# First-layer bias moved from TensorE to GpSimd for all but the last chunk, and the last chunk's evacuation and store split in two

A Trainium2 kernel in raw Bass, reviewed for correctness before it was run.

## The reference

~~~python
import numpy as np
import jax
import jax.numpy as jnp
def _softmax(x, axis=-1):
    return jax.nn.softmax(x, axis=axis)
def _gelu(x):
    return jax.nn.gelu(x, approximate=True)
def _silu(x):
    return jax.nn.silu(x)
def _sigmoid(x):
    return jax.nn.sigmoid(x)
def _layernorm(x, axis=-1, eps=1e-05):
    m = jnp.mean(x, axis=axis, keepdims=True)
    v = jnp.var(x, axis=axis, keepdims=True)
    return (x - m) / jnp.sqrt(v + eps)
def _scatter_add(tgt, idx, src, axis=0):
    return tgt.at[idx].add(src)
def _segment_sum(src, seg, n):
    return jax.ops.segment_sum(src, seg, n)
kernel_name = 'mk_gnn_ffn_d1_gnn_r8_bc4454'
def setup_inputs(seed: int=0):
    np.random.seed(seed)
    _w = jnp.asarray
    def _rec_inputs():
        import jax
        import jax.numpy as jnp
        _gk = jax.random.key(seed)
        x = -0.0003713 + 1 * jax.random.normal(jax.random.fold_in(_gk, 1), (6250, 256), jnp.float32)
        src = jax.random.randint(jax.random.fold_in(_gk, 2), (200000,), 0, 6250, jnp.int32)
        dst = jax.random.randint(jax.random.fold_in(_gk, 3), (200000,), 0, 6250, jnp.int32)
        _o = jnp.argsort(dst, stable=True)
        src = src[_o]
        dst = dst[_o]
        return (x, src, dst)
    x, src, dst = _rec_inputs()
    def _L0_gnn_setup():
        import jax, jax.numpy as jnp
        import numpy as np
        N, C, E = (6250, 256, 100000)
        EPS = 1e-05
        def batch_norm(x, gamma, beta):
            mu = jnp.mean(x, axis=0)
            var = jnp.mean((x - mu) ** 2, axis=0)
            return (x - mu) * jax.lax.rsqrt(var + EPS) * gamma + beta
        key = jax.random.key(seed)
        ks = jax.random.split(key, 12)
        s1 = 1.0 / np.sqrt(C)
        sg = 1.0 / np.sqrt(2 * C)
        s2 = 1.0 / np.sqrt(2 * C)
        return {'x': jax.random.normal(ks[0], (N, C), dtype=jnp.float32), 'edge_index': jax.random.randint(ks[1], (2, E), 0, N, dtype=jnp.int64), 'w1': jax.random.uniform(ks[2], (256, C), jnp.float32, -s1, s1), 'b1': jax.random.uniform(ks[3], (256,), jnp.float32, -s1, s1), 'g1': jnp.ones((256,), jnp.float32), 'bt1': jnp.zeros((256,), jnp.float32), 'wg': jax.random.uniform(ks[4], (512, 512), jnp.float32, -sg, sg), 'bg': jax.random.uniform(ks[5], (512,), jnp.float32, -sg, sg), 'gg': jnp.ones((512,), jnp.float32), 'btg': jnp.zeros((512,), jnp.float32), 'w2': jax.random.uniform(ks[6], (C, 512), jnp.float32, -s2, s2), 'b2': jax.random.uniform(ks[7], (C,), jnp.float32, -s2, s2), 'g2': jnp.ones((C,), jnp.float32), 'bt2': jnp.zeros((C,), jnp.float32)}
    _L0_gnn_all = _L0_gnn_setup()
    _L0_gnn_in = {k: v for k, v in _L0_gnn_all.items() if k in ('w1', 'b1', 'g1', 'bt1', 'wg', 'bg', 'gg', 'btg', 'w2', 'b2', 'g2', 'bt2')}
    del _L0_gnn_all
    def _L0_ffn_setup():
        import jax, jax.numpy as jnp
        import numpy as np
        BN_EPS = 0.001
        def _bn(h, g, b, m, v):
            return g * (h - m) * jax.lax.rsqrt(v + BN_EPS) + b
        key = jax.random.key(seed)
        ks = jax.random.split(key, 8)
        B, F, Df = (256, 64, 256)
        E, H, D = (8, 256, 256)
        s1 = 1.0 / np.sqrt(Df)
        s2 = 1.0 / np.sqrt(H)
        return {'x': jax.random.normal(ks[0], (B, F, Df), jnp.float32), 'Wr': jax.random.normal(ks[1], (Df, E), jnp.float32) * s1, 'br': jnp.zeros((E,), jnp.float32), 'W1': jax.random.normal(ks[2], (E, Df, H), jnp.float32) * s1, 'b1': jnp.zeros((E, H), jnp.float32), 'g1': jnp.ones((E, H), jnp.float32), 'be1': jnp.zeros((E, H), jnp.float32), 'm1': jnp.zeros((E, H), jnp.float32), 'v1': jnp.ones((E, H), jnp.float32), 'W2': jax.random.normal(ks[3], (E, H, H), jnp.float32) * s2, 'b2': jnp.zeros((E, H), jnp.float32), 'g2': jnp.ones((E, H), jnp.float32), 'be2': jnp.zeros((E, H), jnp.float32), 'm2': jnp.zeros((E, H), jnp.float32), 'v2': jnp.ones((E, H), jnp.float32), 'Wo': jax.random.normal(ks[4], (E, H, D), jnp.float32) * s2, 'bo': jnp.zeros((E, D), jnp.float32)}
    _L0_ffn_all = _L0_ffn_setup()
    _L0_ffn_in = {k: v for k, v in _L0_ffn_all.items() if k in ('Wr', 'br', 'W1', 'b1', 'g1', 'be1', 'm1', 'v1', 'W2', 'b2', 'g2', 'be2', 'm2', 'v2', 'Wo', 'bo')}
    del _L0_ffn_all
    return {'x': x, 'src': src, 'dst': dst, 'L0_gnn_w1': _L0_gnn_in['w1'], 'L0_gnn_b1': _L0_gnn_in['b1'], 'L0_gnn_g1': _L0_gnn_in['g1'], 'L0_gnn_bt1': _L0_gnn_in['bt1'], 'L0_gnn_wg': _L0_gnn_in['wg'], 'L0_gnn_bg': _L0_gnn_in['bg'], 'L0_gnn_gg': _L0_gnn_in['gg'], 'L0_gnn_btg': _L0_gnn_in['btg'], 'L0_gnn_w2': _L0_gnn_in['w2'], 'L0_gnn_b2': _L0_gnn_in['b2'], 'L0_gnn_g2': _L0_gnn_in['g2'], 'L0_gnn_bt2': _L0_gnn_in['bt2'], 'L0_ffn_Wr': _L0_ffn_in['Wr'], 'L0_ffn_br': _L0_ffn_in['br'], 'L0_ffn_W1': _L0_ffn_in['W1'], 'L0_ffn_b1': _L0_ffn_in['b1'], 'L0_ffn_g1': _L0_ffn_in['g1'], 'L0_ffn_be1': _L0_ffn_in['be1'], 'L0_ffn_m1': _L0_ffn_in['m1'], 'L0_ffn_v1': _L0_ffn_in['v1'], 'L0_ffn_W2': _L0_ffn_in['W2'], 'L0_ffn_b2': _L0_ffn_in['b2'], 'L0_ffn_g2': _L0_ffn_in['g2'], 'L0_ffn_be2': _L0_ffn_in['be2'], 'L0_ffn_m2': _L0_ffn_in['m2'], 'L0_ffn_v2': _L0_ffn_in['v2'], 'L0_ffn_Wo': _L0_ffn_in['Wo'], 'L0_ffn_bo': _L0_ffn_in['bo']}
def reference(x, src, dst, L0_gnn_w1, L0_gnn_b1, L0_gnn_g1, L0_gnn_bt1, L0_gnn_wg, L0_gnn_bg, L0_gnn_gg, L0_gnn_btg, L0_gnn_w2, L0_gnn_b2, L0_gnn_g2, L0_gnn_bt2, L0_ffn_Wr, L0_ffn_br, L0_ffn_W1, L0_ffn_b1, L0_ffn_g1, L0_ffn_be1, L0_ffn_m1, L0_ffn_v1, L0_ffn_W2, L0_ffn_b2, L0_ffn_g2, L0_ffn_be2, L0_ffn_m2, L0_ffn_v2, L0_ffn_Wo, L0_ffn_bo):
    import jax
    import jax.numpy as jnp
    def _L0_gnn_ref(x, edge_index, w1, b1, g1, bt1, wg, bg, gg, btg, w2, b2, g2, bt2):
        import jax, jax.numpy as jnp
        import numpy as np
        N, C, E = (6250, 256, 100000)
        EPS = 1e-05
        def batch_norm(x, gamma, beta):
            mu = jnp.mean(x, axis=0)
            var = jnp.mean((x - mu) ** 2, axis=0)
            return (x - mu) * jax.lax.rsqrt(var + EPS) * gamma + beta
        res = x
        h = batch_norm(x @ w1.T + b1, g1, bt1)
        src, dst = (edge_index[0], edge_index[1])
        diff = h[src] - h[dst]
        m = jax.ops.segment_max(diff, dst, num_segments=N)
        m = jnp.where(jnp.isfinite(m), m, 0.0)
        hg = jnp.concatenate([h, m], axis=-1)
        hg = jax.nn.gelu(batch_norm(hg @ wg.T + bg, gg, btg))
        out = batch_norm(hg @ w2.T + b2, g2, bt2) + res
        return out
    def _L0_ffn_ref(x, Wr, br, W1, b1, g1, be1, m1, v1, W2, b2, g2, be2, m2, v2, Wo, bo):
        import jax, jax.numpy as jnp
        import numpy as np
        BN_EPS = 0.001
        def _bn(h, g, b, m, v):
            return g * (h - m) * jax.lax.rsqrt(v + BN_EPS) + b
        feat = jnp.mean(x, axis=0)
        w = jax.nn.softmax(feat @ Wr + br, axis=-1)
        h = jnp.einsum('bfd,edh->bfeh', x, W1) + b1
        h = jax.nn.relu(_bn(h, g1, be1, m1, v1))
        h = jnp.einsum('bfeh,ehk->bfek', h, W2) + b2
        h = jax.nn.relu(_bn(h, g2, be2, m2, v2))
        y = jnp.einsum('bfeh,ehd->bfed', h, Wo) + bo
        return jnp.einsum('bfed,fe->bfd', y, w)
    edge_index = jnp.stack([src, dst])
    x = x + _L0_gnn_ref(_layernorm(x, axis=-1), edge_index, L0_gnn_w1, L0_gnn_b1, L0_gnn_g1, L0_gnn_bt1, L0_gnn_wg, L0_gnn_bg, L0_gnn_gg, L0_gnn_btg, L0_gnn_w2, L0_gnn_b2, L0_gnn_g2, L0_gnn_bt2)
    x = x + _L0_ffn_ref(_layernorm(x, axis=-1)[None], L0_ffn_Wr, L0_ffn_br, L0_ffn_W1, L0_ffn_b1, L0_ffn_g1, L0_ffn_be1, L0_ffn_m1, L0_ffn_v1, L0_ffn_W2, L0_ffn_b2, L0_ffn_g2, L0_ffn_be2, L0_ffn_m2, L0_ffn_v2, L0_ffn_Wo, L0_ffn_bo)[0]
    return x
_drawn_inputs = setup_inputs
def setup_inputs(seed=0):
    import zlib
    import numpy as np
    out = dict(_drawn_inputs(seed))
    spreads = {'L0_gnn_g1': (1.0, 0.2),
     'L0_gnn_bt1': (0.0, 0.8),
     'L0_gnn_gg': (1.0, 0.2),
     'L0_gnn_btg': (0.0, 0.1),
     'L0_gnn_g2': (1.0, 0.2),
     'L0_gnn_bt2': (0.0, 0.1),
     'L0_ffn_br': (0.0, 0.518),
     'L0_ffn_b1': (0.0, 0.694),
     'L0_ffn_g1': (1.0, 0.6),
     'L0_ffn_be1': (0.0, 0.707),
     'L0_ffn_m1': (0.0, 0.691),
     'L0_ffn_v1': (1.0, 0.6),
     'L0_ffn_b2': (0.0, 0.495),
     'L0_ffn_g2': (1.0, 0.6),
     'L0_ffn_be2': (0.0, 0.519),
     'L0_ffn_m2': (0.0, 0.513),
     'L0_ffn_v2': (1.0, 0.6),
     'L0_ffn_bo': (0.0, 0.371)}
    factors = {'L0_gnn_b1': 8.0, 'L0_gnn_bg': 8.0, 'L0_gnn_b2': 8.0}
    for name, (base, spread) in spreads.items():
        noise = np.random.default_rng([zlib.crc32(name.encode()), seed]).standard_normal(out[name].shape)
        drawn = base * np.exp(spread * noise) if base else spread * noise
        out[name] = jnp.asarray(drawn.astype(out[name].dtype))
    for name, factor in factors.items():
        out[name] = (out[name] * factor).astype(out[name].dtype)
    return out
~~~

## The kernel before

This version passed the check below.

Parts that the change does not touch are left out, as marked.

~~~python
from contextlib import ExitStack
import numpy as np
import concourse.bass as bass
from concourse import mybir
F32 = mybir.dt.float32
F32R = mybir.dt.float32r
BF16 = mybir.dt.bfloat16
I32 = mybir.dt.int32
ALU = mybir.AluOpType
ACT = mybir.ActivationFunctionType
AXX = mybir.AxisListType.X
P = 128
N = 6250
C = 256
KC = C // P
E = 200000
NE = 8
NT = -(-N // P)
TPC = 7
NCH = NT // TPC
CW = TPC * P
NP = NT * P
TAIL = N - (NT - 1) * P
CUT = 512
PIECES = ((0, CUT), (CUT, CW - CUT))
LASTP = ((0, CUT), (CUT, CW - CUT - (NP - N)))
HW = CW // 2
NG = 7
GS = (8, 8, 6, 6, 6, 6, 6)
GO = tuple(sum(GS[:g]) for g in range(NG + 1))
STEPS = GO[NG]
ROUNDS = 34
WIN = ROUNDS * STEPS
NPE = 4
PSLOT = STEPS - NPE
PG = ROUNDS - 2
PK = PG
SLOTS = 7
BYACT = 4
LEAD = 21
HOTS = 2 * SLOTS
DESCS = 4096
BD = (1, 3, 4, 6)
BA = ((0, 2), (5,))
RAWB = (1, 7)
IDB = 6
GM = 4
LASTW = E - (P - 1) * WIN
Q = WIN // 4
FIRSTG, BLOCKG = 3 * NG, 4
LOOKS = BLOCKG * NT
EARLY = 2 * NE + 5
NZ = 6
QUARTER = (0, 1, 3, 4)
PIECEW = 256
EPS = 1e-5
BN_EPS = 0.001
NEG = -1.0e37
SLOT = 32
KSTACK = 2 * SLOT + NE
FAR = 8191
EW = 3 * KC * C
PW = EW // 2
STEPN = NE * (NT // TPC)
assert NCH * TPC == NT and WIN * P >= E and (P - 1) * WIN < E and 4 * Q == WIN and PG * NPE == P and SLOTS * NG == NT
assert all(n % 2 == 0 for n in GS) and PSLOT % 2 == 0
assert BLOCKG == 4 and FIRSTG + LOOKS == NG * (PK - 1) and PK % 2 == 0 and PK >= 2 * NE
class Plan:
    def __init__(self, nc):
        self.nc = nc
        self.base = -(-nc.sbuf_base // 64) * 64
        self.top = nc.sbuf_usable_end
    def region(self, *names_sizes):
        at, out = self.base, {}
        for name, size in names_sizes:
            out[name] = at
            at += -(-size // 64) * 64
            assert at <= self.top, (name, at, self.top)
        return out, at
    def at(self, name, shape, dtype, offset):
        return self.nc.alloc_sbuf_tensor_at(name, shape, dtype, offset=offset)
def build(nc, io):
    ctx = ExitStack()
    with ctx:
        plan = Plan(nc)
        spare = []
        def sem(name):
            return spare.pop() if spare else ctx.enter_context(nc.semaphore(name))
        def wait(eng, s, value):
            eng.wait_ge(s, value)
        res_d = nc.dram_tensor("res_d", (NP, C), F32, kind="Internal").ap()
        runs = nc.dram_tensor("runs", (N + P * WIN, C), F32, kind="Internal").ap()
        wsp = nc.dram_tensor("wsp", (NE, P, 2 * EW), F32, kind="Internal").ap()
        srcT_d = nc.dram_tensor("srcT_d", (PG, NPE * P), F32, kind="Internal").ap()
        MAT = KC * NP * 4
# ... lines 96 to 133 left out
        ps = ctx.enter_context(nc.psum_tensor("ps", [P, 8, 512], F32))
        def banks(b, n):
            return ps[:, b:b + n, :].rearrange("p b n -> p (b n)")
        def newton(dve, var, eps, sd, rs, t):
# ... lines 138 to 188 left out
        def z_lo(c):
            return zhl[:, c, 1, :, :]
        def z_all(c):
            return zf[:, c, 1, :, :]
        def high_place(c):
# ... lines 194 to 214 left out
        next_i = plan.at("next_i", [P, 1], I32, p2["next"])
        iota = plan.at("iota_i", [P, P], I32, places["part_hi"])
        ones = plan.at("ones", [P, P], F32, p2["ones"])
        cnt = plan.at("cnt", [P, 6, NT], F32, p2["cnt"])
        zr = plan.at("zr", [P, P], BF16, p2["zr"])
        rowi = plan.at("rowi", [1, 2 * P], I32, places["zT"] + STEPS * C * 4 + 512 * 4)
        rowf = plan.at("rowf", [1, 2 * P], F32, places["oh"] + 4 * KC * CUT * 4)
        assert 2 * P <= PIECEW and 4 * KC * CUT * 4 + 2 * P * 4 <= HOTS * NPE * P * 4
        node_i = plan.at("node_i", [P, NT], I32, p2["node"])
        nodef = plan.at("nodef", [P, NT], F32, p2["nodef"])
        nodeneg = plan.at("nodeneg", [P, NT], F32, p2["nodeneg"])
        dst_i = plan.at("dst_i", [P, WIN], I32, places["oh"])
        assert WIN * 4 <= SLOTS * NPE * P * 4 and WIN * 4 <= KC * NPE * P * 4 + PW * 4
        rowg = plan.at("rowg", [P, C], F32, high_place(6) + 3 * KC * C * 4)
        b1r = plan.at("b1r", [P, C], F32, places["oh"] + 6272)
        b1h = plan.at("b1h", [P, C], F32R, places["oh"] + 6272 + C * 4)
        bb = plan.at("bb", [P, C], F32R, places["oh"] + 6272 + 2 * C * 4)
        one2 = plan.at("one2", [P, P], F32R, places["oh"] + 6272 + 3 * C * 4)
        assert 6272 >= WIN * 4 and 6272 + 3 * C * 4 + P * 4 <= SLOTS * NPE * P * 4
        first_len = fine[:, 500:501]
        dst0 = fine[:, 501:502]
        dstz = fine[:, 502:503]
        dstn = fine[:, 503:504]
        s_x = [sem(f"s_x{c}") for c in range(NCH)]
        s_vec, s_w1, s_rg, s_rb, s_dst = sem("s_vec"), sem("s_w1"), sem("s_rg"), sem("s_rb"), sem("s_dst")
        s_zero, s_idn, s_w1s, s_wh, s_wl, s_bb, s_sgn = (sem("s_" + k) for k in "zero idn w1s wh wl bb sgn".split())
        s_mv, s_sd, s_rs, s_h0, s_T, s_hi, s_lo = (sem("s_" + k) for k in "mv sd rs h0 T hi lo".split())
        s_Z, s_z, s_xr, s_store = sem("s_Z"), sem("s_z"), sem("s_xr"), sem("s_store")
        s_bnd, s_src = sem("s_bnd"), sem("s_src")
        s_bnv, s_bsd = sem("s_bnv"), sem("s_bsd")
        s_h0p = sem("s_h0p")
        HEAD_ONLY = s_x + [s_h0p, s_vec, s_w1, s_rg, s_rb, s_zero, s_idn, s_w1s, s_wh, s_wl, s_bb, s_sgn, s_mv, s_sd, s_rs, s_h0, s_T, s_hi, s_lo,
                           s_Z, s_z, s_xr, s_store]
        mv1 = fine[:, 0:14].rearrange("p (t n) -> p t n", n=2)
        sd1, rs1, t1_ = fine[:, 14:21], fine[:, 21:28], fine[:, 28:35]
        st1 = fine[:, 40:82].rearrange("p (t n) -> p t n", n=6)
        nm1 = fine[:, 480:487]
        bmv = fine[:, 90:98].rearrange("p (t n) -> p t n", n=2)
        bsd, brs, bt = fine[:, 100:104], fine[:, 104:108], fine[:, 108:112]
        def bn_moments(dve, blocks, s_var):
            for m in range(blocks):
                dve.bn_aggr(bmv[:, m, :], bnst[:, m, :, :].rearrange("p a b -> p (a b)"))
            dve.drain()
            dve.sem_inc(s_var, 1)
        def bn_affine(dve, blocks, gamma, beta, a, c, s_sqrt, nth):
            dve.wait_ge(s_sqrt, nth)
            newton(dve, bmv[:, 0:blocks, 1], EPS, bsd[:, 0:blocks], brs[:, 0:blocks], bt[:, 0:blocks])
            dve.tensor_tensor(a, brs[:, 0:blocks], gamma, ALU.mult)
            dve.drain()
            dve.tensor_tensor(bt[:, 0:blocks], bmv[:, 0:blocks, 0], a, ALU.mult)
            dve.drain()
            dve.tensor_tensor(c, beta, bt[:, 0:blocks], ALU.subtract)
            dve.drain()
        def bn_vectors(dve, blocks, gamma, beta, a, c, s_var, s_sqrt, nth):
            bn_moments(dve, blocks, s_var)
            bn_affine(dve, blocks, gamma, beta, a, c, s_sqrt, nth)
        def bn_sqrt(act, blocks, s_var, s_sqrt, nth):
            act.wait_ge(s_var, nth)
            act.activation(bsd[:, 0:blocks], bmv[:, 0:blocks, 1], ACT.Sqrt, bias=dv("eps")).then_inc(s_sqrt, 1)
        def rows(dram, c, last):
            return dram[bass.ds(c * CW, CW), :].rearrange("(t p) n -> p t n", p=P)
        with nc.Block() as block:
            @block.sync
            def _(sp):
                sp.dma_start(x_all[:, 0:TPC, :], rows(io["x"], 0, False)).then_inc(s_x[0], 16)
                sp.dma_start(w1r[:], io["w1T"]).then_inc(s_w1, 16)
                sp.dma_start(rowg[:], io["rows"][0:1, :].rearrange("a n -> (a n)").partition_broadcast(P)).then_inc(s_rg, 16)
                sp.dma_start(x_all[:, TPC:2 * TPC, :], rows(io["x"], 1, False)).then_inc(s_x[1], 16)
                sp.dma_start(b1r[:], io["rows"][1:2, :].rearrange("a n -> (a n)").partition_broadcast(P)).then_inc(s_rb, 16)
                sp.dma_start(vecs[:, 0:nvec], io["vecs"]).then_inc(s_vec, 16)
                for c in range(2, NCH - 1):
                    sp.dma_start(x_all[:, c * TPC:(c + 1) * TPC, :], rows(io["x"], c, False)).then_inc(s_x[c], 16)
                a = (NCH - 1) * CW
                sp.wait_ge(s_zero, 1)
                sp.dma_start(x_all[:, NT - TPC:NT - 1, :],
                             io["x"][a:a + (TPC - 1) * P, :].rearrange("(t p) n -> p t n", p=P)).then_inc(s_x[NCH - 1], 16)
                sp.dma_start(x_all[0:TAIL, NT - 1, :], io["x"][N - TAIL:N, :]).then_inc(s_x[NCH - 1], 16)
                for c in range(NCH):
                    sp.wait_ge(s_h0, c + 1)
                    sp.wait_ge(s_h0p, c + 1)
                    if c == 0:
                        sp.wait_ge(s_xr, 1)
                    sp.dma_start(rows(res_d, c, False), x_all[:, c * TPC:(c + 1) * TPC, :]).then_inc(s_store, 16)
                    sp.wait_ge(s_z, c + 1)
                    if c < NCH - 1:
                        sp.dma_start(rows(runs, c, False), z_all(c)).then_inc(s_store, 16)
                    else:
                        sp.dma_start(runs[a:a + (TPC - 1) * P, :].rearrange("(t p) n -> p t n", p=P),
                                     z_all(c)[:, 0:TPC - 1, :]).then_inc(s_store, 16)
                        sp.dma_start(runs[N - TAIL:N, :], z_all(c)[0:TAIL, TPC - 1, :]).then_inc(s_store, 16)
                sp.wait_ge(s_store, 16 * (2 * NCH + 1))
            @block.gpsimd
            def _(pool):
                pool.memset(ident[:], 0.0)
                pool.memset(src_i[:], 0)
                pool.memset(dst_i[:], FAR)
                pool.memset(next_i[:], FAR)
                pool.drain()
                pool.affine_select(out=ident[:], in_=ident[:], compare_op=ALU.not_equal, fill=1.0, base=0,
                                   pattern=[[-1, P]], channel_multiplier=1).then_inc(s_idn, 1)
                pool.memset(ones[:], 1.0).then_inc(s_idn, 1)
                def apply(c):
                    pool.wait_ge(s_rs, c + 1)
                    for t in range(BYACT, TPC):
                        r = pool.tensor_scalar(h0_of(c)[:, t, :], tile_of(x_all, c, t), rs1[:, t:t + 1], nm1[:, t:t + 1], ALU.mult, ALU.add)
                    r.then_inc(s_h0p, 1)
                apply(0)
                windows(pool, dst_i, io["dst"], s_dst)
                with nc.allow_non_contiguous_dma(reason="127 single elements, once"):
                    pool.dma_start(next_i[0:P - 1, :], bass.AP(io["dst"].tensor, WIN, [[WIN, P - 1], [1, 1]])).then_inc(s_dst, 16)
                windows(pool, src_i, io["src"], s_src)
                apply(1)
                pool.wait_ge(s_h0, 1)
                pool.wait_ge(s_h0p, 1)
                pool.tensor_tensor(x_all[:, 0:TPC, :], x_all[:, 0:TPC, :], h0c[:], ALU.add).then_inc(s_xr, 1)
                for c in range(2, NCH):
                    apply(c)
                pool.memset(zr[:], 0.0)
                pool.iota(iota[:], pattern=[[1, P]], base=0, channel_multiplier=0)
                pool.iota(node_i[:], pattern=[[P, NT]], base=0, channel_multiplier=1)
                pool.wait_ge(s_src, 48)
            @block.scalar
            def _(act):
                def root(c):
                    act.wait_ge(s_mv, c + 1)
                    act.activation(sd1, mv1[:, :, 1], ACT.Sqrt, bias=dv("eps")).then_inc(s_sd, 1)
                def apply(c):
                    act.wait_ge(s_rs, c + 1)
                    layer_apply(act, h0_of(c), x_all, c).then_inc(s_h0, 1)
                def hi(c):
                    act.wait_ge(s_T, c + 1)
                    act.activation(h0h[c % 2][:], psk(), ACT.Copy).then_inc(s_hi, 1)
                def z_out(c):
                    act.wait_ge(s_Z, c + 1)
                    act.activation(z_all(c).rearrange("p t n -> p (t n)"), banks(4, 4)[:, 0:TPC * C], ACT.Copy).then_inc(s_z, 1)
                root(0)
                apply(0)
                act.wait_ge(s_w1s, 1)
                act.activation(w1h[:], w1r[:], ACT.Copy).then_inc(s_wh, 1)
                root(1)
                hi(0)
                apply(1)
                root(2)
                hi(1)
                apply(2)
                root(3)
                for c in range(NCH):
                    z_out(c)
                    if c + 2 < NCH:
                        hi(c + 2)
                    if c + 3 < NCH:
                        apply(c + 3)
                    if c + 4 < NCH:
                        root(c + 4)
            @block.vector
            def _(dve):
                dve.memset(x_all[96:P, NT - 1, :], 0.0).then_inc(s_zero, 1)
                dve.memset(dv("eps"), EPS)
                dve.memset(dv("epsb"), BN_EPS)
                dve.drain()
                def measure(c):
                    dve.wait_ge(s_x[c], 32 if c == NCH - 1 else 16)
                    layer_stats(dve, x_all, c, s_mv)
                def norm(c):
                    dve.wait_ge(s_sd, c + 1)
                    if c:
                        dve.wait_ge(s_h0, c)
                        dve.wait_ge(s_h0p, c)
                    newton(dve, mv1[:, :, 1], EPS, sd1, rs1, t1_)
                    dve.scalar_tensor_tensor(out=nm1, in0=mv1[:, :, 0], scalar=-1.0, in1=rs1, op0=ALU.mult, op1=ALU.mult)
                    dve.drain()
                    dve.sem_inc(s_rs, 1)
                def low(c):
                    dve.wait_ge(s_hi, c + 1)
                    dve.tensor_tensor(h0l[c % 2][:], psk(), h0h[c % 2][:].bitcast(F32), ALU.subtract).then_inc(s_lo, 1)
                def penalties():
                    dve.wait_ge(s_dst, 64)
# ... lines 392 to 411 left out
                norm(0)
                dve.wait_ge(s_rg, 16)
                dve.tensor_scalar(rowg[:], rowg[:], 0.0, None, ALU.is_ge)
                dve.drain()
                dve.tensor_scalar(rowg[:], rowg[:], 2.0, -1.0, ALU.mult, ALU.add)
                dve.drain()
                dve.wait_ge(s_w1, 16)
                dve.tensor_tensor(w1r[:], w1r[:], rowg[:].unsqueeze(1).to_broadcast([P, KC, C]), ALU.mult)
                dve.drain()
                dve.sem_inc(s_w1s, 1)
                measure(1)
                dve.wait_ge(s_rb, 16)
                dve.wait_ge(s_idn, 2)
                dve.tensor_tensor(b1r[:], b1r[:], rowg[:], ALU.mult)
                norm(1)
                dve.tensor_copy(one2[:], ones[:])
                dve.tensor_copy(b1h[:], b1r[:])
                dve.tensor_scalar(bb[:], b1r[:], ident[:, 0:1], None, ALU.mult)
                dve.wait_ge(s_wh, 1)
                dve.tensor_tensor(w1l[:], w1r[:], w1h[:].bitcast(F32), ALU.subtract).then_inc(s_wl, 1)
                dve.drain()
                dve.tensor_tensor(bb[SLOT:SLOT + 1, :], b1r[SLOT:SLOT + 1, :], b1h[SLOT:SLOT + 1, :].bitcast(F32), ALU.subtract).then_inc(s_bb, 1)
                low(0)
                measure(2)
                norm(2)
                measure(3)
                low(1)
                dve.wait_ge(s_vec, 16)
                dve.tensor_scalar(dv("sgn"), vec("g1"), 0.0, None, ALU.is_ge)
                dve.drain()
                dve.tensor_scalar(dv("sgn"), dv("sgn"), 2.0, -1.0, ALU.mult, ALU.add)
                dve.drain()
                dve.tensor_tensor(dv("tmp")[:, 0:2], dv("sgn"), vec("g1"), ALU.mult)
                for c in range(NCH - 2):
                    if c + 3 < NCH:
                        norm(c + 3)
                    if c + 4 < NCH:
                        measure(c + 4)
                    low(c + 2)
                penalties()
                bounds()
                table(tabl, P - 1)
                table(tabh, FAR + 1 - P)
            @block.tensor
            def _(pe):
                pe.wait_ge(s_idn, 1)
                def turn(c):
                    pe.wait_ge(s_h0, c + 1)
                    pe.wait_ge(s_h0p, c + 1)
                    if c:
                        pe.wait_ge(s_lo, c)
                    for t in range(TPC):
                        for k in range(KC):
                            r = pe.transpose(banks(2 * k, 2)[:, t * P:(t + 1) * P], h0_of(c)[:, t, k * P:(k + 1) * P], ident[:])
                    r.then_inc(s_T, 1)
                def mm(c):
                    pe.wait_ge(s_lo, c + 1)
                    if c:
                        pe.wait_ge(s_z, c)
                    for t in range(TPC):
                        o, cols = banks(4, 4)[:, t * C:(t + 1) * C], slice(t * P, (t + 1) * P)
                        pe.matmul(o, one2[:], bb[:], start=True, stop=False)
                        r = three(pe, o, [((h0h[c % 2][:, k, cols], h0l[c % 2][:, k, cols]), (w1h[:, k, :], w1l[:, k, :])) for k in range(KC)],
                                  False, True)
                    r.then_inc(s_Z, 1)
                turn(0)
                turn(1)
                pe.wait_ge(s_wl, 1)
                pe.wait_ge(s_bb, 1)
                for c in range(NCH):
                    mm(c)
                    if c + 2 < NCH:
                        turn(c + 2)
        oh = plan.at("oh", [P, HOTS, NPE * P], F32R, places["oh"])
        ids = plan.at("ids", [P, 2, NPE * P], F32, p2["ids"])
        srcf = plan.at("srcf", [P, PG * NPE], F32, places["part_hi"] + P * 4)
        part = plan.at("part", [P, PW], F32, places["part"])
        assert places["part_hi"] == places["part"] + PW * 4 and 2 * PW * 4 >= 3 * 512 * 4
        assert places["zT"] + STEPS * C * 4 + 512 * 4 + PIECEW * 4 <= places["gT"]
        wah = plan.at("wah", [P, KC, 512], F32R, places["part"])
        wa_at = (places["zT"] + STEPS * C * 4, places["part"] + KC * 512 * 4)
        war = [plan.at(f"war{k}", [P, 512], F32, at) for k, at in enumerate(wa_at)]
        wal = [plan.at(f"wal{k}", [P, 512], F32R, at) for k, at in enumerate(wa_at)]
        wbq = plan.at("wbq", [P, PIECEW], F32, places["zT"] + STEPS * C * 4 + 512 * 4)
        part_hi = plan.at("part_hi", [P, PW], F32R, places["part_hi"])
        srcTs = plan.at("srcTs", [P, P], F32, places["part"])
        ahead = plan.at("ahead", [P, P], F32, p2["ids"])
        wrap = plan.at("wrap", [P, P], F32, p2["ids"] + P * 4)
        accT = plan.at("accT", [P, KC, NPE * P], F32, places["acc"])
        zs_at = (places["oh"], p2["tab"], places["oh"] + 2 * KC * CUT * 4)
        assert zs_at[2] + 2 * KC * CUT * 4 <= places["part"] and zs_at[1] + 2 * KC * CUT * 4 <= p2["ids"]
        zs = [plan.at(f"zs{j}", [P, 2, KC, CUT], F32R, at) for j, at in enumerate(zs_at)]
        w = sub(places["oh"], ("tailT", KC * P * 4), ("scan", KC * P * 4), ("fix", C * 4), ("rowx", 3 * P * 4))
        tailT = plan.at("tailT", [P, KC, P], F32, w["tailT"])
# ... lines 506 to 508 left out
        fixi = plan.at("fixi", [P, 1], I32, p2["fixi"])
        s_g = [sem(f"s_g{k}") for k in range(NG)]
        s_st = [sem(f"s_st{k}") for k in range(NG)]
        s_ids, s_ch, s_cp, s_from, s_sel, s_win, s_half, s_count, s_sums, s_prev, s_ends = (sem("s_" + k) for k in "ids ch cp from sel win half count sums prev ends".split())
        s_accS, s_back = sem("s_accS"), sem("s_back")
# ... lines 514 to 519 left out
        NPIECE = 2 * NCH
        ND, NA = NG * len(BD), NG * len(BA)
# ... lines 522 to 541 left out
        with nc.Block() as block:
# ... lines 543 to 555 left out
            def _(act):
                def picks_out(i):
                    two = (4, 2)[i % 2]
                    act.wait_ge(s_acc0, i + 1)
                    act.activation(accT[:].rearrange("p k n -> p (k n)"), banks(two, 2), ACT.Copy).then_inc(s_accS, 1)
                def result(i):
                    two = (4, 2)[(i - 1) % 2]
                    act.wait_ge(s_st[NG - 1], 16 * i)
                    act.wait_ge(s_ch, STEPS * i + 1)
                    act.wait_ge(s_back, i)
                    act.activation(ring[:, PSLOT:STEPS, :].rearrange("p s n -> p (s n)"), banks(two, 2), ACT.Copy).then_inc(s_pe, 1)
                def distance(i, h, g, v):
                    if v == BA[0][0]:
# ... lines 569 to 571 left out
                def one_hots(i, g, j):
                    wait(act, s_ab, NA * i + len(BA) * g + j + 1)
                    slots = slice(hot(i, g, BA[j][0]), hot(i, g, BA[j][-1]) + 1, max(1, BA[j][-1] - BA[j][0]))
                    act.activation(oh[:, slots, :], oh[:, slots, :].bitcast(F32), ACT.Relu, bias=ones[:, 0:1], scale=-1.0).then_inc(s_oha, 1)
                def raw(i, k):
                    if not by_bank(i, k) or k >= GO[NG]:
                        return
                    J = pair(i, k // 2)
                    if k in GO:
                        act.wait_ge(s_g[GO.index(k)], gathered(i, GO.index(k)))
                    if J >= 2:
                        i0, p0 = divmod(J - 2, PSLOT // 2)
                        act.wait_ge(s_ch, STEPS * (i0 + 1) + 2 * p0 + 2)
                    act.activation(ps[:, RAWB[J % 2], :], ring[:, k:k + 2, :].rearrange("p s n -> p (s n)"), ACT.Copy).then_inc(s_cp, 1)
                def high(i):
                    wait(act, s_part, 16 * i + 16)
                    act.activation(part_hi[:], part[:], ACT.Copy).then_inc(s_xh, 1)
                def late_high():
                    act.wait_ge(s_wd, 4)
# ... lines 591 to 606 left out
                def numbers(i, h):
                    wait(act, s_ids, 16 * i + 16)
                    act.activation(ps[:, IDB, :], ids[:, bass.ds(h, 1), :].rearrange("p a n -> p (a n)"), ACT.Copy).then_inc(s_idp, 1)
                def body(i, h, piece):
                    if i:
# ... lines 612 to 625 left out
                act.wait_ge(s_srcT, 1)
                act.activation(srcTs[:], ps[:, 6, 0:P], ACT.Copy).then_inc(s_srcS, 1)
                for c in range(NCH):
                    act.activation(z_hi(c), z_all(c), ACT.Copy).then_inc(s_zh, 1)
                bn_sqrt(act, KC, s_bnv, s_bsd, 1)
                act.activation(dv("fsd"), vecs[:, off["v1"][0]:off["v1"][0] + 32], ACT.Sqrt, bias=dv("epsb")).then_inc(s_fsd, 1)
                act.wait_ge(s_bnd, 1)
                numbers(0, 0)
# ... lines 634 to 641 left out
                def sums(n, m):
                    c, a, w = piece_of(n)
                    act.wait_ge(s_A, GM * n + m + 1)
                    act.activation(gT[:, c, m, a:a + w], ps[:, 4 + m, 0:w], ACT.Identity, bias=dv("bgx", m)).then_inc(s_aev, 1)
                picks_out(PK - 1)
                result(PK)
# ... lines 648 to 712 left out
            def _(dve):
                def chain(i, k):
                    banked = by_bank(i, k)
                    row = ring[:, k, :]
                    if banked:
                        J = pair(i, k // 2)
# ... lines 719 to 768 left out
                def row_low(c):
                    dve.wait_ge(s_zh, c + 1)
                    dve.tensor_tensor(z_lo(c), z_all(c), z_hi(c).bitcast(F32), ALU.subtract).then_inc(s_zl, 1)
                def z_stats(c, last):
                    for m in range(KC):
# ... lines 774 to 894 left out
            def _(pe):
                def look(q):
                    n = q - FIRSTG - 1
                    if 0 <= n < LOOKS:
# ... lines 899 to 906 left out
                        pe.matmul(ps[:, 0, 0:Q + 1], sel[:, t % 2, :], tabh[:, b, :], start=True, stop=False)
                        pe.matmul(ps[:, 0, 0:Q + 1], sel[:, t % 2, :], tabl[:, b, :], start=False, stop=True).then_inc(s_win, 1)
                def late_shift():
                    pe.wait_ge(s_wa, 32)
# ... lines 911 to 913 left out
                def edges_before():
                    pe.wait_ge(s_sums, 1)
                    pe.matmul(ps[:, 0, 0:NT], ahead[:], cnt[:, 2, :], start=True, stop=False)
                    pe.matmul(ps[:, 0, 0:NT], wrap[:], cnt[:, 3, :], start=False, stop=True).then_inc(s_prev, 1)
                def turn_back(i):
                    two = (4, 2)[i % 2]
# ... lines 920 to 925 left out
                def picked(i):
# ... lines 927 to 929 left out
                    for g in range(0, NG):
                        if i == 0:
                            wait(pe, s_zl, g + 1)
                        for v in range(SLOTS):
# ... lines 934 to 937 left out
                            else:
                                wait(pe, s_oha, NA * i + len(BA) * g + (1 if v in BA[0] else 2))
                            for k in range(KC):
                                cols = slice(k * P, (k + 1) * P)
# ... lines 942 to 982 left out
                def sums(n, m):
# ... lines 984 to 989 left out
                    three(pe, ps[:, 4 + m, 0:w],
                          [((wah[:, k, cols], wal[k][:, cols]), (zs[n % 3][:, 0, k, 0:w], zs[n % 3][:, 1, k, 0:w])) for k in range(KC)],
                          True, True).then_inc(s_A, 1)
                pe.wait_ge(s_ch, STEPS * (PK - 1))
                columns(0, 0)
# ... lines 995 to 1008 left out
        with nc.Block() as block:
# ... lines 1010 to 1044 left out
            def _(pool):
                pool.indirect_dma_start(fix[:], None, runs, bass.IndirectOffsetOnAxis(ap=fixi[:], axis=0)).then_inc(s_fg, 16)
                pool.wait_ge(s_p2d, 1)
                pool.indirect_dma_start(runs, bass.IndirectOffsetOnAxis(ap=fixi[:], axis=0), fix[:], None).then_inc(s_fx, 16)
                pool.wait_ge(s_fx, 16)
        q = sub(places["ring"], ("w2h", 4 * C * 4), ("w2l", 4 * C * 4), ("wbh", KC * 512 * 4), ("wbl", KC * 512 * 4),
# ... lines 1051 to 1063 left out
        with nc.Block() as block:
# ... lines 1065 to 1081 left out
            def _(act):
                act.wait_ge(s_wb, 16)
                act.activation(wbh[:], wbr[:], ACT.Copy).then_inc(s_wbh, 1)
                act.wait_ge(s_w2, 16)
                act.activation(w2h[:], w2r[:], ACT.Copy).then_inc(s_w2h, 1)
                for c in range(NCH):
                    for b, (a, w) in enumerate(PIECES):
# ... lines 1089 to 1095 left out
            def _(dve):
# ... lines 1097 to 1108 left out
                def g_out(c, m):
                    dve.wait_ge(s_G, 2 * (GM * c + m) + 2)
                    gs = gT[:, c, m, :]
                    dve.tensor_tensor(gs, banks(4 + 2 * (m % 2), 2)[:, 0:CW], gs, ALU.add).then_inc(s_gev, 1)
                def stats(c, m):
                    for b, (a, w) in enumerate(PIECES):
# ... lines 1115 to 1149 left out
            def _(pe):
# ... lines 1151 to 1157 left out
                def sums(c, m):
                    pe.wait_ge(s_gev, GM * c + m + 1)
                    cols = slice(m * P, (m + 1) * P)
                    for b, (a, w) in enumerate(PIECES):
                        if m == 0:
                            pe.wait_ge(s_ml, 2 * c + b + 1)
                        three(pe, ps[:, 4 + 2 * (m % 2) + b, 0:w],
                              [((wbh[:, k, cols], wbl[:, k, cols]), (mh[:, c % 2, k, a:a + w], ml[:, c % 2, k, a:a + w])) for k in range(KC)],
                              True, True).then_inc(s_G, 1)
                turn(0)
                pe.wait_ge(s_wbl, 1)
# ... lines 1169 to 1185 left out
        NH = 2 * NCH
        fw = plan.at("fw", [P, 3, 2, 3, KC, C], F32R, free0 + MAT)
        y = plan.at("y", [P, 3, TPC, C], F32, free0 + MAT + 3 * 2 * EW * 4)
        s_res = [ctx.enter_context(nc.semaphore(f"s5_res{k}")) for k in range(3)]
        s_fw = [ctx.enter_context(nc.semaphore(f"s6_fw{k}")) for k in range(3)]
        def residual(sp, c):
            sp.dma_start(y[:, c % 3, :, :], rows(res_d, c, False)).then_inc(s_res[c % 3], 16)
        def weights(sp, n):
            sp.dma_start(fw[:, n % 3, :, :, :, :].rearrange("p a j k n -> p (a j k n)").bitcast(F32), wsp[n % NE]).then_inc(s_fw[n % 3], 16)
        assert MAT % 64 == 0 and 3 * 2 * EW * 4 % 64 == 0 and 3 * 2 * EW * 4 + TPC * C * 4 <= 4 * GM * CW * 4
        with nc.Block() as block:
# ... lines 1197 to 1206 left out
            def _(act):
# ... lines 1208 to 1213 left out
                for n in range(1, NH):
# ... lines 1215 to 1219 left out
                    act.wait_ge(s_O, n + 1)
                    act.activation(uh[:, n % 2, 0:2, :], u[:, n % 2, 0:2, :], ACT.Copy).then_inc(s_uh, 1)
                bn_sqrt(act, KC, s_bnv, s_bsd, 3)
            @block.gpsimd
# ... lines 1224 to 1317 left out
        s_rx = [ctx.enter_context(nc.semaphore(f"s5_rx{k}")) for k in range(3)]
        s_out = [sem(f"s6_out{k}") for k in range(3)]
        BHALF = ((0, 4), (4, TPC))
        LAST = NCH - 1
        PAIRS = ((0, 2), (2, 4), (4, 6), (6, 7))
        NPAIR = len(PAIRS)
# ... lines 1324 to 1329 left out
        with nc.Block() as block:
            @block.sync
            def _(sp):
                sp.dma_start(wr[:], io["Wr"]).then_inc(s_wr, 16)
                sp.wait_ge(s_z, 1)
                sp.dma_start(br[0:NE, :], io["br"]).then_inc(s_wr, 16)
                sp.dma_start(bo[:].rearrange("p e n -> p (e n)"), io["bo"].rearrange("e n -> (e n)").partition_broadcast(P)).then_inc(s_bo, 16)
                residual(sp, 1)
                residual(sp, 2)
                for n in range(STEPN):
                    c, e = divmod(n, NE)
                    if c < LAST and e == NE - 1:
                        sp.wait_ge(s_acc, TPC * (n + 1))
                        sp.dma_start(rows(io["out"], c, False), y[:, c % 3, :, :]).then_inc(s_out[c % 3], 16)
                    if n + 3 < STEPN:
                        sp.wait_ge(s_l3, NPAIR * (n + 1))
# ... lines 1346 to 1360 left out
            def _(pool):
                pool.memset(br[:], 0.0).then_inc(s_z, 1)
                for c in range(1, NCH):
                    pool.wait_ge(s_res[c % 3], 16 * (c // 3 + 1))
                    if c < NCH - 1:
                        pool.dma_start(y[:, c % 3, :, :], rows(io["x"], c, False), accum_op=ALU.add).then_inc(s_rx[c % 3], 16)
                    else:
                        a = c * CW
# ... lines 1369 to 1374 left out
            def _(act):
# ... lines 1376 to 1385 left out
                def first_root(h):
                    t0, t1 = BHALF[h]
                    act.wait_ge(s_mv2, h + 1)
                    act.activation(sd1[:, t0:t1], mv1[:, t0:t1, 1], ACT.Sqrt, bias=dv("eps")).then_inc(s_sd2, 1)
                def first_hi(h):
                    t0, t1 = BHALF[h]
                    act.wait_ge(s_N, h + 1)
                    act.activation(hnh[:, 0, :, t0 * P:t1 * P], ps[:, first_bank(h):first_bank(h) + 2, 0:(t1 - t0) * P], ACT.Copy).then_inc(s_nh, 1)
                def root(c):
                    act.wait_ge(s_mv2, c + 2)
                    act.activation(sd1, mv1[:, :, 1], ACT.Sqrt, bias=dv("eps")).then_inc(s_sd2, 1)
                def norm_hi(c, h):
                    t0, t1 = BHALF[h]
                    act.wait_ge(s_N, 2 * c + h + 1)
                    act.activation(hnh[:, c % 2, :, t0 * P:t1 * P], ps[:, 6:8, 0:(t1 - t0) * P], ACT.Copy).then_inc(s_nh, 1)
                def logits_out(c):
                    act.wait_ge(s_L, c + 1)
                    act.activation(lgT[:], banks(6, 2)[0:2 * NE, 0:CW], ACT.Identity, bias=br[:]).then_inc(s_lg, 1)
                def exponent(c):
                    act.wait_ge(s_sub, c + 1)
                    act.activation(wv[:, c % 2, :], wv[:, c % 2, :], ACT.Exp).then_inc(s_exp, 1)
                def evac(l, layer, e, hi):
                    sc, bi = (("fs1", "fc1"), ("fs2", "fc2"))[layer]
                    for m in range(KC):
                        act.wait_ge(s_mm, 2 * l + m + 1)
                        if l:
                            act.wait_ge(s_hl6, 2 * l + m - 1)
                        act.activation(av[:, m, :], block_banks(m), ACT.Relu, bias=dv(bi, 2 * e + m), scale=dv(sc, 2 * e + m)).then_inc(s_ev, 1)
                        act.drain()
                        act.activation(hi[:, m, :], av[:, m, :], ACT.Copy).then_inc(s_ev, 1)
                for h in range(2):
                    first_v(h)
# ... lines 1418 to 1421 left out
                act.wait_ge(s_wr, 32)
                act.activation(wrh, wr[:], ACT.Copy).then_inc(s_wrh, 1)
                v_in(1)
                evac(0, 0, 0, h1h)
# ... lines 1426 to 1447 left out
            def _(dve):
# ... lines 1449 to 1455 left out
                def first_x(h):
                    t0, t1 = BHALF[h]
                    yh = y[:, 0, t0:t1, :].rearrange("p t n -> p (t n)")
                    dve.wait_ge(s_V, h + 1)
                    dve.tensor_tensor(yh, banks(first_bank(h), 2)[:, 0:(t1 - t0) * C], yh, ALU.add).then_inc(s_x1, 1)
                    dve.drain()
                def first_stats(h):
# ... lines 1463 to 1508 left out
                def logits_in(c):
# ... lines 1510 to 1514 left out
                    dve.drain()
                    dve.tensor_tensor(w3(c), w3(c), mx[:, 0, :].unsqueeze(2).to_broadcast([P, TPC, NE]), ALU.subtract).then_inc(s_sub, 1)
                def softmax(c):
                    dve.wait_ge(s_exp, c + 1)
# ... lines 1519 to 1521 left out
                    dve.drain()
                    dve.tensor_tensor(w3(c), w3(c), mx[:, 1, :].unsqueeze(2).to_broadcast([P, TPC, NE]), ALU.mult).then_inc(s_w, 1)
                    dve.drain()
                def biased(n, t):
# ... lines 1526 to 1727 left out
VECS = [("b1", 2), ("g1", 2), ("bt1", 2), ("bg", 4), ("gg", 4), ("btg", 4), ("b2", 2), ("g2", 2), ("bt2", 2),
        ("fb1", 16), ("fg1", 16), ("fbe1", 16), ("fm1", 16), ("v1", 16), ("v2", 16), ("fb2", 16), ("fg2", 16), ("fbe2", 16), ("fm2", 16)]
def kernel(**inputs):
# ... lines 1731 to 1751 left out
    io = {k: nc.dram_tensor("in_" + k, v.shape, I32 if v.dtype.kind == "i" else F32, kind="ExternalInput").ap() for k, v in data.items()}
    io["out"] = nc.dram_tensor("out", (N, C), F32, kind="ExternalOutput").ap()
# ... lines 1754 to 1757 left out
~~~

## The change

The head of the kernel computes the sign-adjusted first linear layer chunk by chunk. For the first six chunks the bias matmul is dropped, and GpSimd instead adds the broadcast row `b1r` to the evacuated chunk before it is stored. The last chunk keeps its bias matmul, so no extra GpSimd step sits at the tail. It is evacuated and stored in two parts, four tiles and then three, so that the first store overlaps the remaining matmuls.

~~~diff
--- before.py
+++ after.py
@@ -49,8 +49,9 @@
 Q = WIN // 4
 FIRSTG, BLOCKG = 3 * NG, 4
 LOOKS = BLOCKG * NT
 EARLY = 2 * NE + 5
+EARLYT = 4
 NZ = 6
 QUARTER = (0, 1, 3, 4)
 PIECEW = 256
 EPS = 1e-5
@@ -241,10 +242,10 @@
         s_mv, s_sd, s_rs, s_h0, s_T, s_hi, s_lo = (sem("s_" + k) for k in "mv sd rs h0 T hi lo".split())
         s_Z, s_z, s_xr, s_store = sem("s_Z"), sem("s_z"), sem("s_xr"), sem("s_store")
         s_bnd, s_src = sem("s_bnd"), sem("s_src")
         s_bnv, s_bsd = sem("s_bnv"), sem("s_bsd")
-        s_h0p = sem("s_h0p")
-        HEAD_ONLY = s_x + [s_h0p, s_vec, s_w1, s_rg, s_rb, s_zero, s_idn, s_w1s, s_wh, s_wl, s_bb, s_sgn, s_mv, s_sd, s_rs, s_h0, s_T, s_hi, s_lo,
+        s_h0p, s_zb = sem("s_h0p"), sem("s_zb")
+        HEAD_ONLY = s_x + [s_h0p, s_zb, s_vec, s_w1, s_rg, s_rb, s_zero, s_idn, s_w1s, s_wh, s_wl, s_bb, s_sgn, s_mv, s_sd, s_rs, s_h0, s_T, s_hi, s_lo,
                            s_Z, s_z, s_xr, s_store]
         mv1 = fine[:, 0:14].rearrange("p (t n) -> p t n", n=2)
         sd1, rs1, t1_ = fine[:, 14:21], fine[:, 21:28], fine[:, 28:35]
         st1 = fine[:, 40:82].rearrange("p (t n) -> p t n", n=6)
@@ -294,16 +295,20 @@
                     sp.wait_ge(s_h0p, c + 1)
                     if c == 0:
                         sp.wait_ge(s_xr, 1)
                     sp.dma_start(rows(res_d, c, False), x_all[:, c * TPC:(c + 1) * TPC, :]).then_inc(s_store, 16)
-                    sp.wait_ge(s_z, c + 1)
                     if c < NCH - 1:
+                        sp.wait_ge(s_zb, c + 1)
                         sp.dma_start(rows(runs, c, False), z_all(c)).then_inc(s_store, 16)
                     else:
-                        sp.dma_start(runs[a:a + (TPC - 1) * P, :].rearrange("(t p) n -> p t n", p=P),
-                                     z_all(c)[:, 0:TPC - 1, :]).then_inc(s_store, 16)
+                        sp.wait_ge(s_z, NCH)
+                        sp.dma_start(runs[a:a + EARLYT * P, :].rearrange("(t p) n -> p t n", p=P),
+                                     z_all(c)[:, 0:EARLYT, :]).then_inc(s_store, 16)
+                        sp.wait_ge(s_z, NCH + 1)
+                        sp.dma_start(runs[a + EARLYT * P:a + (TPC - 1) * P, :].rearrange("(t p) n -> p t n", p=P),
+                                     z_all(c)[:, EARLYT:TPC - 1, :]).then_inc(s_store, 16)
                         sp.dma_start(runs[N - TAIL:N, :], z_all(c)[0:TAIL, TPC - 1, :]).then_inc(s_store, 16)
-                sp.wait_ge(s_store, 16 * (2 * NCH + 1))
+                sp.wait_ge(s_store, 16 * (2 * NCH + 2))
             @block.gpsimd
             def _(pool):
                 pool.memset(ident[:], 0.0)
                 pool.memset(src_i[:], 0)
@@ -326,10 +331,18 @@
                 apply(1)
                 pool.wait_ge(s_h0, 1)
                 pool.wait_ge(s_h0p, 1)
                 pool.tensor_tensor(x_all[:, 0:TPC, :], x_all[:, 0:TPC, :], h0c[:], ALU.add).then_inc(s_xr, 1)
-                for c in range(2, NCH):
-                    apply(c)
+                def bias(c):
+                    pool.wait_ge(s_z, c + 1)
+                    pool.tensor_tensor(z_all(c), z_all(c), b1r[:].unsqueeze(1).to_broadcast([P, TPC, C]), ALU.add).then_inc(s_zb, 1)
+                apply(2)
+                apply(3)
+                pool.wait_ge(s_bb, 1)
+                for c in range(NCH - 1):
+                    bias(c)
+                    if c + 4 < NCH:
+                        apply(c + 4)
                 pool.memset(zr[:], 0.0)
                 pool.iota(iota[:], pattern=[[1, P]], base=0, channel_multiplier=0)
                 pool.iota(node_i[:], pattern=[[P, NT]], base=0, channel_multiplier=1)
                 pool.wait_ge(s_src, 48)
@@ -345,9 +358,13 @@
                     act.wait_ge(s_T, c + 1)
                     act.activation(h0h[c % 2][:], psk(), ACT.Copy).then_inc(s_hi, 1)
                 def z_out(c):
                     act.wait_ge(s_Z, c + 1)
-                    act.activation(z_all(c).rearrange("p t n -> p (t n)"), banks(4, 4)[:, 0:TPC * C], ACT.Copy).then_inc(s_z, 1)
+                    n = TPC if c < NCH - 1 else EARLYT
+                    act.activation(z_all(c)[:, 0:n, :].rearrange("p t n -> p (t n)"), banks(4, 4)[:, 0:n * C], ACT.Copy).then_inc(s_z, 1)
+                    if n < TPC:
+                        act.wait_ge(s_Z, c + 2)
+                        act.activation(z_all(c)[:, n:TPC, :].rearrange("p t n -> p (t n)"), banks(4, 4)[:, n * C:TPC * C], ACT.Copy).then_inc(s_z, 1)
                 root(0)
                 apply(0)
                 act.wait_ge(s_w1s, 1)
                 act.activation(w1h[:], w1r[:], ACT.Copy).then_inc(s_wh, 1)
@@ -469,11 +486,14 @@
                     if c:
                         pe.wait_ge(s_z, c)
                     for t in range(TPC):
                         o, cols = banks(4, 4)[:, t * C:(t + 1) * C], slice(t * P, (t + 1) * P)
-                        pe.matmul(o, one2[:], bb[:], start=True, stop=False)
+                        if c == NCH - 1:
+                            pe.matmul(o, one2[:], bb[:], start=True, stop=False)
                         r = three(pe, o, [((h0h[c % 2][:, k, cols], h0l[c % 2][:, k, cols]), (w1h[:, k, :], w1l[:, k, :])) for k in range(KC)],
-                                  False, True)
+                                  c < NCH - 1, True)
+                        if c == NCH - 1 and t == EARLYT - 1:
+                            r.then_inc(s_Z, 1)
                     r.then_inc(s_Z, 1)
                 turn(0)
                 turn(1)
                 pe.wait_ge(s_wl, 1)
~~~

## The check

The check is the build for the chip, then a run in the instruction-level simulator with its race detector on. The run must end, and the outputs must be finite and agree with the reference within bounds. The ways it can end:

A. it passes
B. a data race: two accesses to the same memory (SBUF, PSUM or DRAM) that nothing orders, a PSUM bank conflict among them
C. a semaphore race: a wait that different increments can meet, or an increment or clear that is not ordered with a wait and can change what the wait sees
D. deadlock or hang: instructions wait on each other for ever, whether the build finds the cycle, the simulator stops, or the run times out
E. NaN or inf turns up in an output or on the way
F. wrong values: finite, but they differ from the reference by more than the check allows
G. a read of memory that was never written or still holds another tile's data, or an access out of bounds
H. the build refuses the kernel: no space, an operand or instruction that the hardware rules do not allow, or a check of the builder such as low-precision accumulation
I. the chip stops the program with an error

## The review, before the run

Sizes: NT = 49, TPC = 7, NCH = 7, C = 256, EARLYT = 4.

**`s_Z` and `s_z`.** TensorE raises `s_Z` once for each of chunks 0 to 5, giving 6. In chunk 6 it raises it at `t == EARLYT - 1` (7) and after the last tile (8). ScalarE's `z_out(6)` waits for `c + 1` = 7 and then `c + 2` = 8. ScalarE raises `s_z` to 6 over chunks 0 to 5, then to 7 and 8. `mm(c)` waits for `s_z >= c`, at most 6. SP waits for `NCH` = 7 before tiles 0–3 and `NCH + 1` = 8 before the rest. Each of the two semaphores is raised only by compute instructions of one engine, `s_Z` by TensorE's matmuls and `s_z` by ScalarE's activations, so no wait can be met by a wrong increment.

**`s_zb` and `s_store`.** `bias(c)` runs for c = 0..5 and SP waits for `c + 1` on the same six. Stores are 2 × 6 for the early chunks and 1 + 3 for the last, 16 DMAs in all, which matches `16 * (2 * NCH + 2)`.

**PSUM.** Tiles take 256 fp32 columns, two per bank. Tiles 0–3 fill banks 4 and 5, tiles 4–5 bank 6, tile 6 bank 7. ScalarE's first copy of chunk 6 reads `0:n * C` = 0:1024, exactly banks 4 and 5, while TensorE writes only banks 6 and 7. The split falls on a bank boundary, so there is no collision.

**Accumulation flags.** Chunks 0–5 pass `c < NCH - 1` as the first flag of `three`, so the product group opens itself. Chunk 6 opens with the bias matmul and passes False. Two tiles share a bank, but their groups run one after the other. The Trainium skill's PSUM page says an opening matmul clears written-bits and not data, so a finished neighbour survives.

**`b1r`.** It is DMA-broadcast to all partitions, multiplied by `rowg` on VectorE, and then only read. GpSimd waits for `s_bb`, raised after that multiply with drains between, so the write is ordered before the read.

Its lifetime is now longer, through `bias(5)`, which may overlap `penalties()`, `bounds()` and `table()`. These bodies are partly unseen, so this place deserves the least trust. `b1r` sits at `oh + 6272`. `dst_i` ends at 1564 × 4 = 6256 and is below it. `bb` and `one2`, directly above `b1r` and `b1h`, were already live through the last `mm` while those VectorE steps could run. A clash would need a scratch tile confined to the 2 KiB of `b1r` and `b1h`, which is unlikely.

**`z_all(c)`.** ScalarE writes it, GpSimd updates it in place after `s_z >= c + 1`, and SP reads it after `s_zb >= c + 1`. For chunk 6 the first DMA reads tiles 0:4 while ScalarE writes 4:7, which are disjoint bytes. `z_hi` and the other visible consumers come in the next block.

**Deadlock.** GpSimd's order is apply 0–3, bias 0, apply 4, bias 1, apply 5, bias 2, apply 6, bias 3–5.
- `bias(0)` needs `z_out(0)`, hence `mm(0)`, hence `turn(1)` with `s_h0p >= 2`, already given.
- `norm(4)` needs `s_h0p >= 4`, already given. It also needs `root(4)`, which follows `z_out(0)`, `hi(2)` and `apply(3)`; `turn(2)` needs only `s_h0p >= 3`.
- `bias(1)` needs `mm(1)`, which needs `s_lo >= 2` and `s_z >= 1`. `norm(5)` needs `s_h0p >= 5`, raised by `apply(4)` before it.
- `bias(2)` and `apply(6)` repeat the pattern with `s_h0p >= 6`.

No wait points back at a later GpSimd step. `c + 4 < NCH` yields applies 4, 5 and 6, each once.

**Addresses.** The middle store covers rows `a + 512` to `a + 768` from tiles 4:6, two tiles on both sides. The tail store is unchanged.

**Numerics.** All seven chunks get the same bias: fp32 addition in six, high plus low rows in one, with only a rounding difference. Padding rows remain in chunk 6 and keep their bias as before.

**Build.** All GpSimd operands are fp32 SBUF; the broadcast form is already used on VectorE. `s_zb` joins `HEAD_ONLY`, so the later pool of spare semaphores gains it back.

Chances: A 91%, B 3%, C 1%, D 1%, E 0.5%, F 2%, G 0.5%, H 0.8%, I 0.2%.

Forecast: A.

## The result

The version passed the check. It also gave the right result on a Trainium2 chip.

## Which parts matter

Each of these was run through the same check:

- the change without its part at lines 298 to 305 (from `sp.wait_ge(s_z, c + 1)`) of the kernel before: failed with a data race ("RaceCondition: Single-core race (core 0) / WRITE(zf_56) without proper synchronization with prior op READ(zf_56) that updates s_store to 32, but this WRITE only waited on s_store >= 0. The prior op is SDMA packets on HWDGE queue of SP (qSPDynamicHW) engines 0,1,2,3,4,5,6,7,8,9,10,11,12,13,14,15 (#13 on engine 0). / Prior Instruction I-114 :  SP DMACopy wait:S[s_z]>=1 out=[dt.float32@runs_set:[[256, 128], [32768, 7], [1, 256]]] in=[dt.float32@zf_56_set+1792:[[25088, 128], [256, 7], [1, 256]]] queue=qSPDynamicHW mode=Copy oob_is_err=True cce_op=AluOpType.b")
- the change without its part at lines 349 to 349 (from `act.activation(z_all(c).rearrange("p t n -> p (t n)"), banks(4, 4)[:, `) of the kernel before: failed with a data race ("PsumBankConflict: PSUM bank conflict (core 0): Activation READ(ps) and the earlier PE WRITE(ps) both use PSUM bank 6, partitions 0-31, and nothing orders them: the earlier instruction is PE instruction #392 and engine Activation is only synchronized with PE instructions through #378. Two engines may not access one 2048-byte PSUM bank within the same 32-partition quadrant at the same time, reads included and whether or not their bytes overlap (here partitions 0-127 on PE and 0-127 on Activation): the bank is one single-ported RAM per partition and the har")
- the change without its part at lines 473 to 475 (from `pe.matmul(o, one2[:], bb[:], start=True, stop=False)`) of the kernel before: deadlocked ("DeadlockException: Deadlock detected! / simulate(): machine quiescent with 6 timeline(s) still parked — deadlock: /   core 0 I-1082: parked on DeviceAcquire { device: Engine { engine: Activation, component: WAIT_STAGE }, role: OTHER, parts: DeviceParts { mask: 65535, mode: 0 } }")

## Why

The change holds because its three coupled parts agree: who adds the bias, how often `s_Z` and `s_z` count, and which semaphore lets SP store. Three runs, with the SP, the ScalarE or the TensorE part put back, each fail; none of them reaches a check of a doubled or missing bias.

**Store after the bias add.** For chunks 0 to 5, ScalarE writes `z_all(c)` and raises `s_z`. GpSimd waits on `pool.wait_ge(s_z, c + 1)`, adds `b1r` in place and raises `s_zb`. SP stores only after `sp.wait_ge(s_zb, c + 1)`. With the old SP part, the store waited on `s_z` alone, and the detector reported a WRITE to `zf_56` unordered with the READ of that store. The DMA named waits `S[s_z]>=1` and takes `s_store` to 32. That is SP's second store, the `runs` store of chunk 0. The message does not print the writer; by the code it is the add in `bias(0)`.

The same message prints a partition step of 25088 elements for `zf_56`, and 25088 = 7 × 2 × 7 × 256. With `zf[:, c, 1, :, :]`, this fits a separate slot per chunk, so one chunk's add does not meet another chunk's data.

**Chunk 6 in two copies.** Tiles of 256 fp32 columns stand two to a bank: tiles 0–3 in banks 4 and 5, tiles 4–5 in bank 6, tile 6 in bank 7. TensorE raises `s_Z` to 7 at `t == EARLYT - 1` and to 8 at the end. The first ScalarE copy stops at `n * C` = 1024 columns, the end of bank 5. With the old single copy, ScalarE waited only for `s_Z` 7 but read all seven tiles, and the run failed with a PSUM bank conflict on bank 6. An `EARLYT` of 3 would put the split inside bank 5, so the copy and the write of tile 3 could meet there with nothing to order them (not run).

**The eighth increment.** With the old TensorE part, `s_Z` is raised once per chunk and ends at 7. In ScalarE's order, `z_out(6)` waits for 7, copies, then waits at `act.wait_ge(s_Z, c + 2)` for 8. In TensorE's order `mm(6)` is the last call and makes the seventh increment; none follows. SP's later `sp.wait_ge(s_z, NCH + 1)` depends on the second copy. That run deadlocked with an Activation instruction parked. The message names neither the semaphore nor the trip, so the link to this wait is read from the code.

**Opening the product group.** With no bias matmul, chunks 0 to 5 must open the group themselves, which `c < NCH - 1` does. Chunk 6 still starts with `pe.matmul(o, one2[:], bb[:], start=True, stop=False)` and passes False. By the Trainium skill's PSUM page, a group whose first matmul lacks the clearing flag adds where bits are set. A plain False would therefore have mixed an earlier chunk's sums into later ones (not run).

**Completion.** There are 12 stores for chunks 0–5 and 4 for chunk 6. Their 16 × 16 matches `16 * (2 * NCH + 2)`.

**GpSimd order.** `apply(4)` to `apply(6)` each stand right after `bias(0)` to `bias(2)`, and each bias needs only norms whose applies stand earlier. Other orders were not run.

**Not settled.** Part of the VectorE code that may run beside the later adds is left out. That nothing overwrites `b1r` while `bias` reads it rests on the clean run and not on a visible line. No run removes `pool.wait_ge(s_bb, 1)`. Since TensorE already waits for `s_bb` before `mm(0)`, the path `s_Z`, `s_z` to GpSimd implies the order as well. No run isolates the GpSimd part or the rounding of the two bias routes.

## On a chip

Here the chip gave the right result as well, so the question is closed for that run. A simulator pass alone would leave open how the engines' real timing falls; the Trainium skill's PSUM page says colliding accesses on the chip return wrong data or drop writes, but the orderings above rest on semaphores in the code and not on timing. How often the chip run was repeated is not shown.

## The review in hindsight

The forecast was right. The deciding steps were the counts: `s_Z` to 8 against the waits for 7 and 8, `s_zb` raised six times against six waits, and "Tiles 0–3 fill banks 4 and 5, tiles 4–5 bank 6, tile 6 bank 7", which put the split on a bank boundary. The three runs with a part left out fail at those couplings: the store racing the add, the conflict on bank 6, and a run that stops with ScalarE parked.

Two steps were weaker. The lifetime of `b1r` was closed with "which is unlikely"; with the VectorE bodies left out no firmer closing was available, and the review named it as the least trusted place. The build check leaned on "the broadcast form is already used on VectorE", which does not by itself show that GpSimd takes it; the passing build settled that.

The review also treated `s_bb` as the order for `b1r` without noting that TensorE already waits for it before `mm(0)`. That is harmless.

## What to carry to other kernels

When a step is added between a producer and a store, move the store's wait to the new step's semaphore; leaving it on the old one let the store race the in-place add. When a PSUM evacuation is split to overlap with matmuls still running, count the columns per bank and put the split on a bank boundary, and check that each copy waits for the last matmul into its banks, because a copy reaching into a bank still being written was reported as a conflict. When an extra signal is added in the last trip, recount every increment and wait on both sides: one missing increment can leave the waiter parked for ever.
